# A change to a kernel

A Trainium2 kernel in raw Bass. Each change is traced through the code before it is run; then its result is given, and at the end why.

## The inputs

From the reference program:

~~~python
kernel_name = 'mk_adaln_d2_jaxref_r8_b175e1'
~~~

The reference program's inputs, by name, type and shape:

~~~text
L0_attn_x: float32 [16, 256, 128]
L0_attn_Wq: float32 [128, 128]
L0_attn_bq: float32 [128]
L0_attn_Wk: float32 [128, 128]
L0_attn_bk: float32 [128]
L0_attn_Wv: float32 [128, 128]
L0_attn_bv: float32 [128]
L0_attn_Wo: float32 [128, 128]
L0_attn_bo: float32 [128]
L0_attn_scale: float32 [1]
L0_ffn_router_weight: float32 [32, 128]
L0_ffn_e_score_bias: float32 [32]
L0_ffn_gate_up_proj: float32 [32, 128, 128]
L0_ffn_down_proj: float32 [32, 128, 64]
L0_ffn_shared_gate_w: float32 [128, 128]
L0_ffn_shared_up_w: float32 [128, 128]
L0_ffn_shared_down_w: float32 [128, 128]
L0_c: float32 [16, 128]
L0_wmod: float32 [128, 768]
L1_attn_qkv_w: float32 [384, 128]
L1_attn_qkv_b: float32 [384]
L1_attn_out_w: float32 [128, 128]
L1_attn_out_b: float32 [128]
L1_attn_gate_w: float32 [128, 128]
L1_attn_gate_b: float32 [128]
L1_attn_pos_bias: float32 [38, 16]
L1_attn_scale_embed: float32 [38, 8]
L1_attn_if_gain: float32 [16]
L1_ffn_Wr: float32 [128, 8]
L1_ffn_br: float32 [8]
L1_ffn_W1: float32 [8, 128, 128]
L1_ffn_b1: float32 [8, 128]
L1_ffn_W2: float32 [8, 128, 128]
L1_ffn_b2: float32 [8, 128]
L1_c: float32 [16, 128]
L1_wmod: float32 [128, 768]
~~~

## The kernel

This version passes the check below. Parts that the changes do not touch are left out, as marked.

~~~python
from contextlib import ExitStack
import numpy as np
import concourse.bass as bass
from concourse import mybir
ALU = mybir.AluOpType
ACT = mybir.ActivationFunctionType
AX_X = mybir.AxisListType.X
F32 = mybir.dt.float32
BF16 = mybir.dt.bfloat16
U32 = mybir.dt.uint32
P = 128
B, L, D = 16, 256, 128
T = B * L
NT = T // P
TB = L // P
H, HD = 16, 8
HJ, HG = 4, 4
E0, I0, TOP_K = 32, 64, 6
PAIRS = E0 // 2
E1 = 8
CAP = T // E1
# ... lines 22 to 38 left out
def shape_constants():
    freqs = (THETA ** (-np.arange(0, HD, 2, dtype=np.float32) / HD)).astype(np.float32)
    ang = np.arange(L, dtype=np.float32)[:, None] * freqs
    cos = np.repeat(np.cos(ang), 2, axis=1)
    sin = np.repeat(np.sin(ang), 2, axis=1)
    sin[:, 0::2] *= -1
    q, k = np.arange(P)[:, None], np.arange(P)[None, :]
    later = np.where(k > q, NEG, 0.0).astype(np.float32)
    masks = np.stack([np.tile(later[:, None], (1, 4, 1)), np.tile(later.T[:, None], (1, 4, 1))], 1)
    n = np.arange(L).reshape(TB, P).T[:, :, None]
    early = np.where(n < np.array(ORDER)[None, None, :], NEG, 0.0).astype(np.float32)
    pair = np.zeros((96, PAIRS, P), np.float32)
    for part in range(3):
        for e in range(E0):
            pair[32 * part + e, e // 2, 64 * (e % 2):64 * (e % 2) + 64] = 1
    return {
        "c_ident": np.eye(P, dtype=np.float32),
        "c_cos": np.repeat(cos.T, H, axis=0).astype(np.float32),
        "c_sin": np.repeat(sin.T, H, axis=0).astype(np.float32),
# ... lines 58 to 63 stand in the diff
    }
def build(nc, t, out):
    ctx = ExitStack()
    with ctx:
        def sb(name, shape, dt=F32):
            return ctx.enter_context(nc.sbuf_tensor(name, shape, dt))
        def sem(name):
            return ctx.enter_context(nc.semaphore(name))
        ps = ctx.enter_context(nc.psum_tensor("ps", [P, 8, 512], F32))
        s = {"out": out}
        s["ident"] = sb("ident", [P, P])
        s["identb"] = sb("identb", [P, P], BF16)
        s["x"] = sb("x", [P, NT, D])
# ... lines 77 to 84 left out
def load_stream(nc, s, t, ps, sb, sem):
    x, modT = s["x"], s["modT"]
    with ExitStack() as ctx:
# ... lines 88 to 92 left out
        loaded = ctx.enter_context(nc.semaphore("ls_loaded"))
# ... lines 94 to 98 left out
        def _(sp):
            sp.dma_start(cT[:], t["cT"]).then_inc(loaded, 16)
            sp.dma_start(wm[:], t["wmod"]).then_inc(loaded, 16)
            sp.dma_start(s["ident"][:], t["c_ident"]).then_inc(loaded, 16)
            sp.dma_start(x[:], t["L0_attn_x"].rearrange("b (k p) d -> p (b k) d", p=P)).then_inc(loaded, 16)
        @block.scalar
        def _(act):
            act.wait_ge(loaded, 64)
# ... lines 107 to 116 left out
        def _(v):
            c = Count()
            v.wait_ge(loaded, 64)
            nc.vector.tensor_copy(s["identb"][:], s["ident"][:]).then_inc(dve, c.up())
# ... lines 121 to 127 left out
            for layer in range(2):
                scales, gates = modT[:, layer, 1:6:3, :], modT[:, layer, 2:6:3, :]
                nc.vector.tensor_scalar(scales, scales, 1.0, None, ALU.add).then_inc(dve, c.up())
                nc.vector.tensor_scalar(g1[:, layer], gates, 0.0, 2.0, ALU.is_ge, ALU.mult).then_inc(dve, c.up())
                nc.vector.tensor_scalar(g2[:, layer], gates, -1.0, None, ALU.mult).then_inc(dve, c.up())
# ... lines 133 to 137 left out
                nc.vector.scalar_tensor_tensor(gates, g1[:, layer], -1.0, g2[:, layer], ALU.add, ALU.mult
# ... lines 139 to 157 left out
def attention0(nc, s, t, ps):
    x, modT, ident, identb = s["x"], s["modT"], s["ident"], s["identb"]
# ... lines 160 to 163 left out
    with ExitStack() as ctx:
        def sb(name, shape, dt=F32):
            return ctx.enter_context(nc.sbuf_tensor("a0_" + name, shape, dt))
        def sem(name):
            return ctx.enter_context(nc.semaphore("a0_" + name))
# ... lines 169 to 195 left out
        parts_d = nc.dram_tensor("a0_parts_d", [2 * 3, P, L], BF16).ap()
        nparts_d = nc.dram_tensor("a0_nparts_d", [H, 3, L], BF16).ap()
        loaded, cleared, masks_done = sem("loaded"), sem("cleared"), sem("masks_done")
# ... lines 199 to 207 left out
        d_full, d_read = sem("d_full"), sem("d_read")
# ... lines 209 to 224 left out
        def _(sp):
            sp.dma_start(w[:], t["a0_w"]).then_inc(loaded, 16)
            sp.dma_start(bcol[:], t["a0_b"]).then_inc(loaded, 16)
            sp.dma_start(bvrow[:], t["L0_attn_bv"].partition_broadcast(P)).then_inc(loaded, 16)
            sp.dma_start(scale[:], t["L0_attn_scale"].partition_broadcast(P)).then_inc(loaded, 16)
            sp.dma_start(cosk[:], t["c_cos"]).then_inc(loaded, 16)
            sp.dma_start(sink[:], t["c_sin"]).then_inc(loaded, 16)
            sp.dma_start(maskf[:], t["c_masks"]).then_inc(loaded, 16)
            sp.wait_ge(cleared, 2)
            def spread_parts(b):
# ... lines 235 to 238 left out
                for n, m in RUNS:
                    rows = slice(HD * n, HD * (n + m))
                    one = parts_d[TERMS[n][0]].rearrange("(d h) n -> d (h n)", h=H)
                    sp.dma_start(qs[rows, b.k % 3].rearrange("p h n -> p (h n)"),
                                 one.unsqueeze(0).to_broadcast([m, HD, H * L])).then_inc(spread, 16)
# ... lines 244 to 252 left out
        def _(pool):
            nc.gpsimd.memset(unit[:], 1.0).then_inc(cleared, 1)
            pool.wait_ge(cleared, 2)
            def rstd_of(b):
                pool.wait_ge(stats_done, b.x + 1)
                nc.gpsimd.tensor_tensor(rstd[:], mv[:, :, 1], s["eps"][:, 0:TB], ALU.add).then_inc(rstd_done, 1)
                pool.wait_ge(rstd_done, b.x * 2 + 1)
                nc.gpsimd.tensor_tensor(rstd[:], rstd[:], s["pm5"][:, 0:TB], ALU.pow).then_inc(rstd_done, 1)
            def split_parts(b):
                pool.wait_ge(rotated, b.x * 2 + 2)
                pool.wait_ge(a_read, b.x * A_STEPS + 3)
                nc.gpsimd.tensor_tensor(ra[:], ra[:], rb[:], ALU.add).then_inc(summed, 1)
                pool.wait_ge(summed, b.x * 4 + 1)
                hold(pool, stored, STORE, b, 0)
                nc.gpsimd.tensor_tensor(parts[:, :, 0, :], ra[:], unit[:].unsqueeze(2).to_broadcast([P, 2, L]), ALU.mult).then_inc(summed, 1)
# ... lines 268 to 270 left out
                nc.gpsimd.tensor_tensor(parts[:, :, 1, :], ra[:], unit[:].unsqueeze(2).to_broadcast([P, 2, L]), ALU.mult).then_inc(summed, 1)
# ... lines 272 to 278 left out
        def _(act):
# ... lines 280 to 282 left out
            def exps(g, n):
                def step(b):
# ... lines 285 to 288 left out
                    if n < 2:
                        dst, src = pr[:, g % 2, 2 * n:2 * n + 2, 0:L], ps[:, bank].rearrange("p (j n) -> p j n", j=2)
                    else:
                        dst, src = pr[:, g % 2, :, L:L + P], ps[:, bank].rearrange("p (j n) -> p j n", j=HJ)
                    nc.scalar.activation(dst, src, ACT.Exp).then_inc(exp_done, 1)
# ... lines 294 to 301 left out
            def turned(b):
                act.wait_ge(d_full, b.x * D_STEPS + 3)
                nc.scalar.activation(onT[:], ps[:, 7, 0:L], ACT.Copy).then_inc(d_read, 1)
            def projected(b):
                act.wait_ge(d_full, b.x * D_STEPS + 4)
# ... lines 307 to 314 left out
        def _(pe):
            pe.wait_ge(cleared, 2)
# ... lines 317 to 412 left out
            def turn_outputs(k):
                def step(b):
# ... lines 415 to 421 left out
                    mm.then_inc(d_full, 1)
                return step
            def turn_normal(b):
# ... lines 425 to 428 left out
                mm.then_inc(d_full, 1)
            def project_out(b):
                pe.wait_ge(d_read, b.x * D_STEPS + 3)
                nc.tensor.matmul(ps[:, 7, 0:L], w[:, 5, :], onT[:], start=True, stop=True).then_inc(d_full, 1)
            def turn_back(b):
# ... lines 434 to 436 left out
                mm.then_inc(d_full, 1)
# ... lines 438 to 448 left out
        def _(v):
            nc.vector.memset(ks[32:TOP + 3], 1.0).then_inc(cleared, 1)
            v.wait_ge(loaded, 112)
# ... lines 452 to 476 left out
            def rotate(which):
                def step(b):
# ... lines 479 to 482 left out
                    nc.vector.scalar_tensor_tensor(ra[:, which, :], ps[:, 6, 0:L], bcol[:, 2 * which:2 * which + 1],
                                                   cs[:], ALU.add, ALU.mult).then_inc(rotated, 1)
                    nc.vector.scalar_tensor_tensor(rb[:, which, :], ps[:, 6, L:2 * L],
                                                   bcol[:, 2 * which + 1:2 * which + 2], sn[:],
                                                   ALU.add, ALU.mult).then_inc(a_read, 1)
# ... lines 488 to 495 left out
            def maxima(g, n):
                def step(b):
                    v.wait_ge(m_full, b.x * UN + 3 * g + n + 1)
                    bank = ps[:, (3 * g + n) % 2]
                    if n < 2:
                        dst, src = nmax[:, b.k % 3, 1, 2 * n:2 * n + 2, g], bank.rearrange("p (j n) -> p j n", j=2)
                    else:
                        dst, src = nmax[:, b.k % 3, 0, :, g], bank.rearrange("p (j n) -> p j n", j=HJ)
                    nc.vector.tensor_reduce(dst, src, AX_X, ALU.max, negate=True).then_inc(m_read, 1)
# ... lines 505 to 519 left out
            def divide(k):
                def step(b):
                    oT = ps[:, 7].rearrange("p (g j r) -> p g j r", g=HG, j=HJ)
                    v.wait_ge(d_full, b.x * D_STEPS + 1 + k)
# ... lines 524 to 532 left out
            def residual(b):
                v.wait_ge(d_full, b.x * D_STEPS + 5)
                xs = x[:, bass.ds(b.x * TB, TB), :]
# ... lines 536 to 543 left out
def experts0(nc, s, t, ps):
    x, modT, ident = s["x"], s["modT"], s["ident"]
    NI, K, UNITS = T // MT, MT // P, PAIRS + 1
    HALVES = MT // L
    with ExitStack() as ctx:
        def sb(name, shape, dt=F32):
            return ctx.enter_context(nc.sbuf_tensor("e0_" + name, shape, dt))
        def sem(name):
            return ctx.enter_context(nc.semaphore("e0_" + name))
        wg, wu, wd = sb("wg", [P, UNITS, P]), sb("wu", [P, UNITS, P]), sb("wd", [P, UNITS, D])
        wr = sb("wr", [P, E0])
# ... lines 555 to 567 left out
        loaded, setup = sem("loaded"), sem("setup")
# ... lines 569 to 594 left out
        def _(sp):
            for dst, name in ((wg, "e0_wg"), (wu, "e0_wu"), (wd, "e0_wd"), (wr, "e0_wr"), (pairf, "c_pair")):
                sp.dma_start(dst[:], t[name]).then_inc(loaded, 16)
            sp.dma_start(bias[:], t["L0_ffn_e_score_bias"].partition_broadcast(P)).then_inc(loaded, 16)
        @block.gpsimd
        def _(pool):
            def rstd_of(b):
                pool.wait_ge(stats_done, b.x + 1)
                nc.gpsimd.tensor_tensor(rstd[:], mv[:, :, 1], s["eps"][:, 0:K], ALU.add).then_inc(rstd_done, 1)
# ... lines 604 to 634 left out
        def _(pe):
# ... lines 636 to 675 left out
            def turn_tokens(b):
# ... lines 677 to 679 left out
                for k in range(K):
                    mm = nc.tensor.transpose(ps[:, 1, k * P:(k + 1) * P], y[:, k, :], ident[:])
                mm.then_inc(a_full, 1)
            def route(b):
                pe.wait_ge(a_read, b.x * A + 1)
                for k in range(K):
                    mm = nc.tensor.matmul(ps[:, 1, k * E0:(k + 1) * E0], hT[:, b.k % 2, k * P:(k + 1) * P], wr[:],
                                          start=True, stop=True)
                mm.then_inc(a_full, 1)
            def turn_weights(b):
                pe.wait_ge(a_read, b.x * A + 2)
                pe.wait_ge(comb_done, b.x + 1)
                for k in range(K):
                    mm = nc.tensor.transpose(ps[0:E0, 1, k * P:(k + 1) * P], sel[:, k, :], ident[:])
# ... lines 694 to 697 left out
        def _(v):
            v.wait_ge(loaded, 96)
# ... lines 700 to 702 left out
            wide = [P, K, E0]
            lg = ps[:, 1, 0:K * E0].rearrange("p (k e) -> p k e", e=E0)
            def statistics(b):
                for k in range(K):
                    nc.vector.bn_stats(stat[:, k, :], x[:, bass.ds(b.x * K + k, 1), :].rearrange("p a d -> p (a d)")
                                       ).then_inc(dve, 1)
            def moments(b):
                v.wait_ge(dve, b.x * DVE + 4)
                hold(v, a_read, A, b, 0)
                nc.vector.tensor_copy(cb[:], modT[:, 0, 4, bass.ds(b.x * HALVES, HALVES)])
                nc.vector.tensor_copy(sbb[:], modT[:, 0, 3, bass.ds(b.x * HALVES, HALVES)])
# ... lines 714 to 716 left out
            def normalise(b):
                v.wait_ge(rstd_done, b.x * 2 + 2)
                for k in range(K):
                    n = nc.vector.tensor_scalar(y[:, k, :], x[:, bass.ds(b.x * K + k, 1), :].rearrange("p a d -> p (a d)"),
                                                mv[:, k, 0:1], rstd[:, k:k + 1], ALU.subtract, ALU.mult)
                n.then_inc(y_done, 1)
            def logits(b):
# ... lines 724 to 727 left out
                nc.vector.tensor_tensor(ex[:], lg, mx[:].unsqueeze(2).to_broadcast(wide), ALU.subtract
# ... lines 729 to 731 left out
            def softmax(b):
                c = Count(b.x * DVE + 5)
                v.wait_ge(exp_done, b.x + 1)
                nc.vector.tensor_reduce(den[:], ex[:], AX_X, ALU.add).then_inc(dve, c.up())
# ... lines 736 to 738 left out
                nc.vector.tensor_tensor(rw[:], ex[:], den[:].unsqueeze(2).to_broadcast(wide), ALU.mult
                                        ).then_inc(dve, c.up())
                v.wait_ge(dve, c.now())
                nc.vector.tensor_tensor(cor[:, :, 0:E0], rw[:], bias[:].unsqueeze(1).to_broadcast(wide), ALU.add
# ... lines 743 to 757 left out
            def chosen(b):
# ... lines 759 to 762 left out
                nc.vector.tensor_tensor(sel[:], sel[:], rw[:], ALU.mult).then_inc(dve, c.up())
                v.wait_ge(dve, c.now())
                nc.vector.tensor_reduce(den[:], sel[:], AX_X, ALU.add).then_inc(dve, c.up())
            def weights(b):
# ... lines 767 to 772 left out
                nc.vector.tensor_tensor(sel[:], sel[:], den[:].unsqueeze(2).to_broadcast(wide), ALU.mult
# ... lines 774 to 790 left out
            def hidden(u):
                def step(b):
# ... lines 793 to 796 left out
                    if u == 0:
                        nc.vector.tensor_tensor(hm[:, par], sg[:, par], ps[:, 4 + par], ALU.mult).then_inc(up_done, 1)
# ... lines 799 to 801 left out
                    nc.vector.tensor_tensor(up[:, par], sg[:, par], ps[:, 4 + par], ALU.mult).then_inc(up_done, 1)
                    v.wait_ge(up_done, b.x * UNITS + u + 1)
                    nc.vector.tensor_tensor(hm[:, par], up[:, par], ps[:, 6 + par], ALU.mult).then_inc(hidden_done, 1)
                return step
            def gate(b):
                hold(v, sum_read, 1, b, 0)
                nc.vector.tensor_copy(gb[:], modT[:, 0, 5, bass.ds(b.x * HALVES, HALVES)]).then_inc(gate_done, 1)
            def residual(b):
                v.wait_ge(o_full, b.x + 1)
                xs = x[:, bass.ds(b.x * K, K), :]
                nc.vector.tensor_tensor(xs, xs, ps[:, 1, :].rearrange("p (k d) -> p k d", d=D), ALU.add
                                        ).then_inc(o_read, 1)
            run(v, between([hidden(u) for u in range(UNITS)],
                           [(0, "A", statistics), (1, "A", moments), (2, "A", normalise), (3, "O", residual),
                            (6, "A", logits), (8, "A", softmax), (9, "A", top_eight), (10, "A", replace_six),
                            (11, "A", chosen), (12, "A", weights), (14, "A", split_first), (15, "A", split_rest),
                            (16, "U", gate)]))
def experts1(nc, s, t, ps):
    x, modT, ident = s["x"], s["modT"], s["ident"]
# ... lines 821 to 826 stand in the diff
            return ctx.enter_context(nc.sbuf_tensor("e1_" + name, shape, dt))
        def sem(name):
            return ctx.enter_context(nc.semaphore("e1_" + name))
        w1, w2 = sb("w1", [P, E1, D]), sb("w2", [P, E1, D])
        b1, b2 = sb("b1", [P, E1]), sb("b2", [P, E1, D])
        wr, br = sb("wr", [P, E1]), sb("br", [P, E1])
# ... lines 833 to 839 stand in the diff
        ex, oh, pick = sb("ex", [P, KG, E1]), sb("oh", [P, KG, E1]), sb("pick", [P, KG, E1])
        gate = sb("gate", [P, NT])
# ... lines 842 to 853 stand in the diff
        stats_done, rstd_done, y_done = sem("stats_done"), sem("rstd_done"), sem("y_done")
        t_full, h_done, l_full, b_full = sem("t_full"), sem("h_done"), sem("l_full"), sem("b_full")
# ... lines 856 to 898 stand in the diff
                pool.wait_ge(stats_done, g + 1)
                nc.gpsimd.tensor_tensor(rstd[:], mv[:, :, 1], s["eps"][:, 0:1].to_broadcast([P, KG]), ALU.add
                                        ).then_inc(rstd_done, 1)
                pool.wait_ge(rstd_done, g * 2 + 1)
                nc.gpsimd.tensor_tensor(rstd[:], rstd[:], s["pm5"][:, 0:1].to_broadcast([P, KG]), ALU.pow
                                        ).then_inc(rstd_done, 1)
            def scatter(g):
                pool.wait_ge(slot_done, g + 1)
                pool.wait_ge(hg_done, g + 1)
                if g == 0:
# ... lines 909 to 915 stand in the diff
            for g in range(NG):
# ... lines 917 to 929 stand in the diff
                act.wait_ge(t_full, g + 1)
                if g >= 2:
                    act.wait_ge(b_full, g - 1)
                for k in range(BG):
                    b = g * BG + k
                    a = nc.scalar.activation(hT[:, g % 2, k * L:(k + 1) * L], ps[:, k // 2, (k % 2) * L:(k % 2 + 1) * L],
# ... lines 936 to 940 left out
            def take_slots(e):
                act.wait_ge(xT_full, e + 1)
                if e >= 2:
                    act.wait_ge(u_full, e - 1)
                nc.scalar.activation(xT[:, e % 2], ps[:, e % 2], ACT.Copy).then_inc(xT_done, 1)
            def hidden(e):
                act.wait_ge(u_full, e + 1)
# ... lines 948 to 954 stand in the diff
                exps(g)
                if g + 2 < NG:
                    modulate(g + 2)
            for e in range(E1 + 1):
                if e < E1:
                    take_slots(e)
# ... lines 961 to 963 left out
        def _(pe):
            def turn_tokens(g):
# ... lines 966 to 968 left out
                for k in range(KG):
                    mm = nc.tensor.transpose(ps[:, k // 4, (k % 4) * P:(k % 4 + 1) * P], y[:, k, :], ident[:])
                mm.then_inc(t_full, 1)
            def route(g):
# ... lines 973 to 975 left out
                for k in range(KG):
                    mm = nc.tensor.matmul(ps[:, 4, k * E1:(k + 1) * E1], hT[:, g % 2, k * P:(k + 1) * P], wr[:],
                                          start=True, stop=True)
                mm.then_inc(l_full, 1)
            def turn_hidden(g):
                if g >= 1:
                    pe.wait_ge(hg_done, g)
                for k in range(KG):
                    mm = nc.tensor.transpose(ps[:, 2 + k // 4, (k % 4) * P:(k % 4 + 1) * P],
                                             hT[:, g % 2, k * P:(k + 1) * P], ident[:])
                mm.then_inc(b_full, 1)
            def count(g):
                pe.wait_ge(chosen, g + 1)
                if g >= 1:
                    pe.wait_ge(slot_done, g)
                nc.tensor.matmul(ps[:, 5, 0:KG * E1], upto[:], ohb[:].rearrange("p k e -> p (k e)"),
                                 start=True, stop=False)
# ... lines 993 to 1003 stand in the diff
                if e >= 2:
                    pe.wait_ge(hid_done, e - 1)
                nc.tensor.matmul(ps[:, 2 + e % 2, :], w1[:, e, :], xT[:, e % 2], start=True, stop=True
                                 ).then_inc(u_full, 1)
# ... lines 1008 to 1014 stand in the diff
                mm.then_inc(d_full, 1)
            pe.wait_ge(setup, 1)
            nc.tensor.transpose(ps[0:B, 7, 0:D], modT[:, 1, 5, :], ident[:]).then_inc(gbT_full, 1)
            turn_tokens(0)
            route(0)
# ... lines 1020 to 1026 left out
            for e in range(E1 + 2):
                if e < E1:
                    turn_slots(e)
                if 1 <= e < E1 + 1:
# ... lines 1031 to 1034 left out
        def _(v):
            c, cs = Count(), Count()
            wide = [P, KG, E1]
            def normalise(g):
# ... lines 1039 to 1047 left out
                for k in range(KG):
                    n = nc.vector.tensor_scalar(y[:, k, :], x[:, g * KG + k, :],
                                                mv[:, k, 0:1], rstd[:, k:k + 1], ALU.subtract, ALU.mult)
                n.then_inc(y_done, 1)
            def choose(g):
                gt = gate[:, g * KG:(g + 1) * KG]
                v.wait_ge(l_full, g + 1)
                nc.vector.tensor_tensor(lg[:], ps[:, 4, 0:KG * E1].rearrange("p (k e) -> p k e", e=E1),
                                        br[:].unsqueeze(1).to_broadcast(wide), ALU.add).then_inc(lg_read, 1)
# ... lines 1057 to 1059 left out
                nc.vector.tensor_tensor(ex[:], lg[:], mx[:].unsqueeze(2).to_broadcast(wide), ALU.subtract
                                        ).then_inc(logits_done, 1)
                v.wait_ge(exp_done, g + 1)
                nc.vector.tensor_reduce(den[:], ex[:], AX_X, ALU.add).then_inc(dve, c.up())
# ... lines 1064 to 1066 left out
                nc.vector.tensor_tensor(ex[:], ex[:], den[:].unsqueeze(2).to_broadcast(wide), ALU.mult
# ... lines 1068 to 1071 left out
                nc.vector.tensor_tensor(oh[:], ex[:], gt.unsqueeze(2).to_broadcast(wide), ALU.is_equal
                                        ).then_inc(dve, c.up())
                v.wait_ge(dve, c.now())
                nc.vector.tensor_tensor(oh[:], oh[:], rank[:].unsqueeze(1).to_broadcast(wide), ALU.mult
# ... lines 1076 to 1079 left out
                nc.vector.tensor_tensor(ohx[:, :, 1:].rearrange("p e k -> p k e"), oh[:],
                                        mx[:].unsqueeze(2).to_broadcast(wide), ALU.is_equal).then_inc(dve, c.up())
# ... lines 1082 to 1084 left out
                nc.vector.tensor_copy(ohb[:], ohx[:, :, 1:].rearrange("p e k -> p k e")).then_inc(dve, c.up())
                nc.vector.tensor_tensor_scan(seen[:].rearrange("p e k -> p (e k)"), keep[:].rearrange("p e k -> p (e k)"),
                                             ohx[:].rearrange("p e k -> p (e k)"), 0.0, ALU.mult, ALU.add
                                             ).then_inc(dve, c.up())
                v.wait_ge(dve, c.now())
                nc.vector.tensor_copy(seenb[:], seen[:, :, 0:KG].rearrange("p e k -> p k e")).then_inc(chosen, 1)
# ... lines 1091 to 1100 stand in the diff
                pos = ps[:, 5, 0:KG * E1].rearrange("p (k e) -> p k e", e=E1)
                nc.vector.scalar_tensor_tensor(oh[:], pos, float(CAP), ohx[:, :, 1:].rearrange("p e k -> p k e"),
                                               ALU.is_lt, ALU.mult).then_inc(dve, c.up())
                nc.vector.tensor_tensor(pick[:], pos, base[:].unsqueeze(1).to_broadcast(wide), ALU.add
                                        ).then_inc(dve, c.up())
                v.wait_ge(dve, c.now())
                nc.vector.tensor_tensor(pick[:], pick[:], oh[:], ALU.mult).then_inc(dve, c.up())
                v.wait_ge(dve, c.now())
                nc.vector.tensor_reduce(slotf[:], pick[:], AX_X, ALU.add).then_inc(dve, c.up())
# ... lines 1110 to 1116 stand in the diff
            for e in range(E1):
                nc.vector.memset(rank[:, e:e + 1], float(E1 - e))
                nc.vector.memset(base[:, e:e + 1], float(CAP * e) - FAR).then_inc(dve, c.up())
# ... lines 1120 to 1126 stand in the diff
            v.wait_ge(gbT_full, 1)
            nc.vector.tensor_copy(gbT[:], ps[0:B, 7, 0:D]).then_inc(gbT_done, 1)
            normalise(1)
            for g in range(NG):
                choose(g)
                weigh(g)
# ... lines 1133 to 1157 stand in the diff
    NU = len(UNITS)
    GUNITS = [NU - 3, NU - 2]
    VUNITS = [u for u in range(NU) if u not in GUNITS]
    NG, NV = len(GUNITS), len(VUNITS)
    RING = NU - 1
    W = NO * H
    WK = -(-W // 64) * 64
    INV = float(1.0 / np.sqrt(np.float32(HD)))
    assert NU % 2 == 0
    with ExitStack() as ctx:
        def sb(name, shape, dt=F32):
            return ctx.enter_context(nc.sbuf_tensor("a1_" + name, shape, dt))
        def sem(name):
            return ctx.enter_context(nc.semaphore("a1_" + name))
# ... lines 1172 to 1199 left out
        loaded, setup = sem("loaded"), sem("setup")
# ... lines 1201 to 1203 left out
        d_full, d_read = sem("d_full"), sem("d_read")
# ... lines 1205 to 1208 left out
        biased, max_done, shifted = sem("biased"), sem("max_done"), sem("shifted")
        exp_done = sem("exp_done")
        pv_full, pv_read = sem("pv_full"), sem("pv_read")
        added = sem("added")
# ... lines 1213 to 1217 left out
        def shift(pad, b, o0, n):
            a = pad[:, b.k % 3, PAD - ORDER[o0]:PAD - ORDER[o0] + L]
            return bass.AP(tensor=a.tensor, offset=a.offset, ap=[list(a.ap[0]), [1, n], [1, L]])
# ... lines 1221 to 1239 left out
        def _(sp):
            for dst, name in ((w, "a1_w"), (bcol, "a1_b"), (ifg, "a1_ifg"), (emb, "a1_emb"), (headsum, "c_headsum"),
                              (early, "c_early")):
                sp.dma_start(dst[:], t[name]).then_inc(loaded, 16)
            sp.dma_start(pbr[:], t["a1_pb"].partition_broadcast(P)).then_inc(loaded, 16)
        @block.gpsimd
        def _(pool):
# ... lines 1247 to 1250 left out
            def rstd_of(b):
                pool.wait_ge(stats_done, b.x + 1)
                nc.gpsimd.tensor_tensor(rstd[:], mv[:, :, 1], s["eps"][:, 0:TB], ALU.add).then_inc(rstd_done, 1)
                pool.wait_ge(rstd_done, b.x * 2 + 1)
                nc.gpsimd.tensor_tensor(rstd[:], rstd[:], s["pm5"][:, 0:TB], ALU.pow).then_inc(rstd_done, 1)
            def products(u):
                def step(b):
                    pool.wait_ge(a_read, b.x * A + 2)
                    hold(pool, qk_full, 1, b, 0)
                    for o0, n in runs(UNITS[u]):
                        m = nc.gpsimd.tensor_tensor(prod[:, o0:o0 + n, :],
                                                    q[:, b.k % 3].unsqueeze(1).to_broadcast([P, n, L]),
                                                    shift(kp, b, o0, n), ALU.mult)
                    m.then_inc(prod_g, 1)
                return step
            def add(u):
                def step(b):
                    a = acc[:, b.k % 3]
                    if u < NU:
                        n = len(UNITS[u])
                        pool.wait_ge(pv_read, b.x * NU + u + 1)
                        hold(pool, added, NU + 1, b, u - 1)
                        nc.gpsimd.tensor_tensor(a[:, 0:n], a[:, 0:n], yv[:, (u - 1) % RING, 0:n], ALU.add
                                                ).then_inc(added, 1)
                    else:
                        pool.wait_ge(added, b.x * (NU + 1) + NU - 1)
                        nc.gpsimd.tensor_tensor(a[:, 0:2], a[:, 0:2], a[:, 2:4], ALU.add).then_inc(added, 1)
                        pool.wait_ge(added, b.x * (NU + 1) + NU)
                        nc.gpsimd.tensor_tensor(a[:, 0], a[:, 0], a[:, 1], ALU.add).then_inc(added, 1)
                return step
            run(pool, [("Q", products(GUNITS[0]))] + [("V", add(1)), ("A", rstd_of), ("V", add(2)),
                 ("V", add(3)), ("Q", products(GUNITS[1]))] + [("V", add(u)) for u in range(4, NU + 1)])
        @block.scalar
        def _(act):
# ... lines 1285 to 1312 left out
            def exps(u):
                def step(b):
                    act.wait_ge(shifted, b.x + 1)
                    rows = slice(UNITS[u][0] * H, (UNITS[u][-1] + 1) * H)
                    nc.scalar.activation(pe8[:, :, rows, :],
                                         lg[:].rearrange("p (k w) -> p k w", k=TB)[:, :, rows].unsqueeze(3)
                                         .to_broadcast([P, TB, len(UNITS[u]) * H, HD]), ACT.Exp).then_inc(exp_done, 1)
                return step
            def projected(b):
                act.wait_ge(d_full, b.x * DD + 1)
# ... lines 1323 to 1329 left out
        def _(pe):
# ... lines 1331 to 1380 left out
            def turn_exps(u):
                def step(b):
                    hold(pe, pv_read, NU, b, u - 1)
                    pe.wait_ge(exp_done, b.x * NU + u + 1)
                    for n, o in enumerate(UNITS[u]):
                        for k in range(TB):
                            row = pe8[:, k, o * H:(o + 1) * H, :].rearrange("p h d -> p (h d)")
# ... lines 1388 to 1399 left out
            def project_out(b):
# ... lines 1401 to 1404 left out
                nc.tensor.matmul(ps[:, 7, 0:L], w[:, 4, :], og[:], start=True, stop=True).then_inc(d_full, 1)
            def turn_back(b):
# ... lines 1407 to 1409 left out
                mm.then_inc(d_full, 1)
            run(pe, [("V", turn_exps(0)), ("V", turn_exps(1)), ("Q", head_sums(2)), ("V", turn_exps(2)),
                     ("Q", head_sums(7)), ("V", turn_exps(3)), ("Q", head_sums(3)), ("V", turn_exps(4)),
                     ("D", project_out), ("Q", head_sums(4)), ("V", turn_exps(5)), ("D", turn_back),
# ... lines 1414 to 1419 left out
        def _(v):
            v.wait_ge(loaded, 112)
# ... lines 1422 to 1460 left out
            def logits(b):
# ... lines 1462 to 1470 left out
                nc.vector.tensor_tensor(lg[:], lg[:], pb[:].rearrange("p k w -> p (k w)"), ALU.add
                                        ).then_inc(biased, 1)
            def softmax_shift(b):
                byoffset = lg[:].rearrange("p (k o h) -> p k o h", h=H, k=TB)
                v.wait_ge(biased, b.x + 1)
# ... lines 1476 to 1482 left out
            def weighted(u):
                def step(b):
# ... lines 1485 to 1487 left out
                    dst = yv[:, (u - 1) % RING] if u else acc[:, b.k % 3]
# ... lines 1489 to 1498 left out
            def reciprocals(b):
# ... lines 1500 to 1502 left out
                nc.vector.tensor_copy(denw[:].rearrange("p k (h d) -> p k h d", d=HD),
                                      den[:].unsqueeze(3).to_broadcast([P, TB, H, HD])).then_inc(den_done, 1)
            def gate_over_sums(b):
                v.wait_ge(r_full, b.x + 1)
                v.wait_ge(gs_done, b.x + 1)
                nc.vector.tensor_tensor(gs[:, b.k % 3], gs[:, b.k % 3], ps[:, 7, 0:L], ALU.mult).then_inc(r_read, 1)
            def gated(b):
                v.wait_ge(added, b.x * (NU + 1) + NU + 1)
# ... lines 1511 to 1513 left out
                nc.vector.tensor_tensor(og[:], acc[:, b.k % 3, 0], gs[:, b.k % 3], ALU.mult).then_inc(og_done, 1)
            def residual(b):
                v.wait_ge(d_full, b.x * DD + 2)
                xs = x[:, bass.ds(b.x * TB, TB), :]
# ... lines 1518 to 1576 left out
~~~

## The check

Each version is built for the chip and then run in the instruction-level simulator with its race detector on. The run must end, and the outputs must be finite and agree with the reference within bounds. A version can fail by a data race, a semaphore race, a deadlock, NaN or inf, wrong values, a read of memory that it has not written, or a refusal by the build. The simulator fills memory that was never written with NaN and refuses most reads of bytes that still belong to an earlier tile.

## Change 1, to the kernel above

~~~diff
--- before.py
+++ after.py
@@ -58,6 +58,7 @@
         "c_masks": masks,
         "c_early": early,
         "c_pair": pair,
+        "c_tok": (np.arange(NT)[None, :] * P + np.arange(P)[:, None]).astype(np.float32),
         "c_upto": np.triu(np.ones((P, P), np.float32)),
         "c_headsum": np.pad(np.kron(np.eye(H, dtype=np.float32), np.ones((HD, 1), np.float32)),
                             ((0, 0), (3 * H, 3 * H))),
@@ -821,6 +822,7 @@
     NG, KG = 4, 8
     BG = KG // TB
     SL = CAP // P
+    TOK, ROW = D, 2 * D + 1
     FAR = float(1 << 16)
     with ExitStack() as ctx:
         def sb(name, shape, dt=F32):
@@ -833,7 +835,8 @@
         rank, base = sb("rank", [P, E1]), sb("base", [P, E1])
         uptof, upto, ones = sb("uptof", [P, P]), sb("upto", [P, P], BF16), sb("ones", [P, P], BF16)
         gbT, gbB = sb("gbT", [B, D]), sb("gbB", [P, NT, D])
-        gate2 = sb("gate2", [P, NT, D])
+        tokf, tok = sb("tokf", [P, NT]), sb("tok", [P, E1, SL], U32)
+        empty = sb("empty", [P, ROW])
         stat, mv, rstd = sb("stat", [P, KG, 6]), sb("mv", [P, KG, 2]), sb("rstd", [P, KG])
         y, hT = sb("y", [P, KG, D]), sb("hT", [P, 2, KG * P])
         lg, mx, den = sb("lg", [P, KG, E1]), sb("mx", [P, KG]), sb("den", [P, KG])
@@ -842,12 +845,10 @@
         ohx, keep, seen = sb("ohx", [P, E1, KG + 1]), sb("keep", [P, E1, KG + 1]), sb("seen", [P, E1, KG + 1])
         ohb, seenb = sb("ohb", [P, KG, E1], BF16), sb("seenb", [P, KG, E1], BF16)
         slotf, slot = sb("slotf", [P, KG]), sb("slot", [P, NT], U32)
-        hg = sb("hg", [P, NT, D])
-        back = sb("back", [P, NT, D])
-        xs, xT = sb("xs", [P, 4, SL, D]), sb("xT", [P, 2, CAP])
-        hid, ys = sb("hid", [P, 2, CAP]), sb("ys", [P, 4, SL, D])
-        xs_d = nc.dram_tensor("e1_xs_d", [E1 * CAP, D], F32).ap()
-        ys_d = nc.dram_tensor("e1_ys_d", [E1 * CAP, D], F32).ap()
+        rows = sb("rows", [P, NT, ROW])
+        xs, xT = sb("xs", [P, E1, SL, ROW]), sb("xT", [P, 2, CAP])
+        hid, ys = sb("hid", [P, 2, CAP]), sb("ys", [P, E1, SL, D])
+        xs_d = nc.dram_tensor("e1_xs_d", [E1 * CAP, ROW], F32).ap()
         gb_d = nc.dram_tensor("e1_gb_d", [B, D], F32).ap()
         loaded, setup, cleared, zeroed = sem("loaded"), sem("setup"), sem("cleared"), sem("zeroed")
         gbT_full, gbT_done, gb_stored, gb_loaded = sem("gbT_full"), sem("gbT_done"), sem("gb_stored"), sem("gb_loaded")
@@ -856,43 +857,34 @@
         lg_read, logits_done, exp_done, chosen = sem("lg_read"), sem("logits_done"), sem("exp_done"), sem("chosen")
         counted, slot_done, hg_done = sem("counted"), sem("slot_done"), sem("hg_done")
         scattered, dve, dve_s = sem("scattered"), sem("dve"), sem("dve_s")
-        xs_in = [sem(f"xs_in{e}") for e in range(4)]
+        xs_in = [sem(f"xs_in{e}") for e in range(E1)]
         xT_full, xT_done, u_full, hid_done = sem("xT_full"), sem("xT_done"), sem("u_full"), sem("hid_done")
-        d_full, ys_done = sem("d_full"), sem("ys_done")
-        ys_out = [sem(f"ys_out{e}") for e in range(4)]
-        gathered = [sem(f"gathered{i}") for i in range(8)]
-        scaled, x_done, out_done = sem("scaled"), sem("x_done"), sem("out_done")
+        d_full, biased, ys_done = sem("d_full"), sem("biased"), sem("ys_done")
+        x_out, added = sem("x_out"), sem("added")
         block = ctx.enter_context(nc.Block())
         def row(e):
             return slice(e * CAP, (e + 1) * CAP)
         @block.sync
         def _(sp):
-            for dst, name in ((wr, "L1_ffn_Wr"), (uptof, "c_upto"), (b1, "e1_b1"), (w1, "e1_w1"), (w2, "e1_w2")):
+            for dst, name in ((wr, "L1_ffn_Wr"), (uptof, "c_upto"), (tokf, "c_tok"), (b1, "e1_b1"), (w1, "e1_w1"),
+                              (w2, "e1_w2")):
                 sp.dma_start(dst[:], t[name]).then_inc(loaded, 16)
             sp.dma_start(br[:], t["L1_ffn_br"].partition_broadcast(P)).then_inc(loaded, 16)
             sp.dma_start(b2[:].rearrange("p e d -> p (e d)"),
                          t["L1_ffn_b2"].rearrange("e d -> (e d)").partition_broadcast(P)).then_inc(loaded, 16)
             sp.wait_ge(cleared, 1)
-            sp.dma_start(xs_d.rearrange("(k p) d -> p k d", p=P), back[:]).then_inc(zeroed, 16)
+            sp.dma_start(xs_d.rearrange("(k p) w -> p k w", p=P),
+                         empty[:].unsqueeze(1).to_broadcast([P, NT, ROW])).then_inc(zeroed, 16)
             sp.wait_ge(gbT_done, 1)
             sp.dma_start(gb_d, gbT[:]).then_inc(gb_stored, 16)
             sp.wait_ge(gb_stored, 16)
             for k in range(TB):
                 sp.dma_start(gbB[:].rearrange("p (b k) d -> p k b d", k=TB)[:, k],
                              gb_d.partition_broadcast(P)).then_inc(gb_loaded, 16)
+            sp.dma_start(s["out"].rearrange("b (k p) d -> p (b k) d", p=P), x[:]).then_inc(x_out, 16)
             sp.wait_ge(scattered, NT * 16)
             for e in range(E1):
-                if e >= 4:
-                    sp.wait_ge(xT_full, e - 3)
-                sp.dma_start(xs[:, e % 4], xs_d[row(e)].rearrange("(k p) d -> p k d", p=P)).then_inc(xs_in[e % 4], 16)
-            for e in range(E1):
-                sp.wait_ge(ys_done, e + 1)
-                sp.dma_start(ys_d[row(e)].rearrange("(k p) d -> p k d", p=P), ys[:, e % 4]).then_inc(ys_out[e % 4], 16)
-            out = s["out"].rearrange("b (k p) d -> p (b k) d", p=P)
-            for i in range(8):
-                sp.wait_ge(x_done, i + 1)
-                sp.dma_start(out[:, 4 * i:4 * i + 4], x[:, 4 * i:4 * i + 4]).then_inc(out_done, 16)
-            sp.wait_ge(out_done, 8 * 16)
+                sp.dma_start(xs[:, e], xs_d[row(e)].rearrange("(k p) w -> p k w", p=P)).then_inc(xs_in[e], 16)
         @block.gpsimd
         def _(pool):
             def rstd_of(g):
@@ -909,7 +901,7 @@
                     pool.wait_ge(zeroed, 16)
                 for k in range(g * KG, (g + 1) * KG):
                     nc.gpsimd.indirect_dma_start(
-                        xs_d, bass.IndirectOffsetOnAxis(ap=slot[:, k:k + 1], axis=0), hg[:, k, :], None,
+                        xs_d, bass.IndirectOffsetOnAxis(ap=slot[:, k:k + 1], axis=0), rows[:, k, :], None,
                         bounds_check=E1 * CAP - 1, oob_is_err=False).then_inc(scattered, 16)
             rstd_of(0)
             rstd_of(1)
@@ -917,13 +909,15 @@
                 if g + 2 < NG:
                     rstd_of(g + 2)
                 scatter(g)
-            for e in range(4):
-                pool.wait_ge(ys_out[e], 32)
-            pool.wait_ge(zeroed, 16)
-            for k in range(NT):
-                nc.gpsimd.indirect_dma_start(
-                    back[:, k, :], None, ys_d, bass.IndirectOffsetOnAxis(ap=slot[:, k:k + 1], axis=0),
-                    bounds_check=E1 * CAP - 1, oob_is_err=False).then_inc(gathered[k // 4], 16)
+            pool.wait_ge(x_out, 16)
+            out = s["out"].rearrange("b l d -> (b l) d")
+            for e in range(E1):
+                pool.wait_ge(ys_done, e + 1)
+                for k in range(SL):
+                    nc.gpsimd.indirect_dma_start(
+                        out, bass.IndirectOffsetOnAxis(ap=tok[:, e, k:k + 1], axis=0), ys[:, e, k, :], None,
+                        bounds_check=T - 1, oob_is_err=False, compute_op=ALU.add).then_inc(added, 16)
+            pool.wait_ge(added, NT * 16)
         @block.scalar
         def _(act):
             def modulate(g):
@@ -948,7 +942,7 @@
                 if e >= 2:
                     act.wait_ge(d_full, e - 1)
                 nc.scalar.activation(hid[:, e % 2], ps[:, 2 + e % 2], ACT.Relu, bias=b1[:, e:e + 1]).then_inc(hid_done, 1)
-            act.wait_ge(loaded, 112)
+            act.wait_ge(loaded, 128)
             modulate(0)
             modulate(1)
             for g in range(NG):
@@ -993,11 +987,11 @@
                 nc.tensor.matmul(ps[:, 5, 0:KG * E1], ones[:], seenb[:].rearrange("p k e -> p (k e)"),
                                  start=False, stop=True).then_inc(counted, 1)
             def turn_slots(e):
-                pe.wait_ge(xs_in[e % 4], 16 * (e // 4 + 1))
+                pe.wait_ge(xs_in[e], 16)
                 if e >= 2:
                     pe.wait_ge(xT_done, e - 1)
                 for k in range(SL):
-                    mm = nc.tensor.transpose(ps[:, e % 2, k * P:(k + 1) * P], xs[:, e % 4, k, :], ident[:])
+                    mm = nc.tensor.transpose(ps[:, e % 2, k * P:(k + 1) * P], xs[:, e, k, 0:D], ident[:])
                 mm.then_inc(xT_full, 1)
             def up(e):
                 pe.wait_ge(xT_done, e + 1)
@@ -1008,7 +1002,7 @@
             def down(e):
                 pe.wait_ge(hid_done, e + 1)
                 if e >= 2:
-                    pe.wait_ge(ys_done, e - 1)
+                    pe.wait_ge(biased, e - 1)
                 for k in range(SL):
                     mm = nc.tensor.matmul(ps[:, 6 + e % 2, k * P:(k + 1) * P], hid[:, e % 2, k * P:(k + 1) * P],
                                           w2[:, e, :], start=True, stop=True)
@@ -1091,10 +1085,14 @@
                 nc.vector.tensor_copy(ohx[:, :, 0], seen[:, :, KG]).then_inc(dve, c.up())
             def weigh(g):
                 v.wait_ge(b_full, g + 1)
+                if g == 0:
+                    v.wait_ge(gb_loaded, 32)
                 for k in range(2):
                     at = slice(g * KG + 4 * k, g * KG + 4 * k + 4)
-                    n = nc.vector.tensor_tensor(hg[:, at, :], ps[:, 2 + k, :].rearrange("p (k d) -> p k d", d=D),
-                                                gate[:, at].unsqueeze(2).to_broadcast([P, 4, D]), ALU.mult)
+                    wide = gate[:, at].unsqueeze(2).to_broadcast([P, 4, D])
+                    nc.vector.tensor_tensor(rows[:, at, TOK + 1:], gbB[:, at], wide, ALU.mult)
+                    n = nc.vector.tensor_tensor(rows[:, at, 0:D], ps[:, 2 + k, :].rearrange("p (k d) -> p k d", d=D),
+                                                wide, ALU.mult)
                 n.then_inc(hg_done, 1)
             def place(g):
                 v.wait_ge(counted, g + 1)
@@ -1110,7 +1108,9 @@
                 v.wait_ge(dve, c.now())
                 nc.vector.tensor_scalar(slot[:, g * KG:(g + 1) * KG], slotf[:], FAR, None, ALU.add
                                         ).then_inc(slot_done, 1)
-            nc.vector.memset(back[:], 0.0).then_inc(cleared, 1)
+            nc.vector.memset(empty[:, 0:TOK], 0.0)
+            nc.vector.memset(empty[:, TOK:TOK + 1], float(T))
+            nc.vector.memset(empty[:, TOK + 1:], 0.0).then_inc(cleared, 1)
             nc.vector.memset(ones[:], 1.0)
             nc.vector.memset(ohx[:], 0.0)
             nc.vector.memset(keep[:], 1.0)
@@ -1120,7 +1120,8 @@
             v.wait_ge(dve, c.now())
             nc.vector.memset(keep[:, :, 0], 0.0).then_inc(dve, c.up())
             v.wait_ge(dve, c.now())
-            v.wait_ge(loaded, 112)
+            v.wait_ge(loaded, 128)
+            nc.vector.tensor_copy(rows[:, :, TOK], tokf[:])
             nc.vector.tensor_copy(upto[:], uptof[:]).then_inc(setup, 1)
             v.wait_ge(setup, 1)
             normalise(0)
@@ -1133,25 +1134,14 @@
                 if g + 2 < NG:
                     normalise(g + 2)
                 place(g)
-            v.wait_ge(gb_loaded, 32)
-            for i in range(8):
-                at = slice(4 * i, 4 * i + 4)
-                n = nc.vector.tensor_tensor(gate2[:, at], gbB[:, at], gate[:, at].unsqueeze(2).to_broadcast([P, 4, D]),
-                                            ALU.mult)
-            n.then_inc(scaled, 1)
             for e in range(E1):
+                v.wait_ge(xs_in[e], 16)
+                nc.vector.tensor_copy(tok[:, e], xs[:, e, :, TOK])
                 v.wait_ge(d_full, e + 1)
-                if e >= 4:
-                    v.wait_ge(ys_out[e % 4], 16)
-                nc.vector.tensor_tensor(ys[:, e % 4], ps[:, 6 + e % 2, :].rearrange("p (k d) -> p k d", d=D),
-                                        b2[:, e].unsqueeze(1).to_broadcast([P, SL, D]), ALU.add).then_inc(ys_done, 1)
-            v.wait_ge(scaled, 1)
-            for i in range(8):
-                at = slice(4 * i, 4 * i + 4)
-                v.wait_ge(gathered[i], 64)
-                nc.vector.tensor_tensor(back[:, at], back[:, at], gate2[:, at], ALU.mult).then_inc(scaled, 1)
-                v.wait_ge(scaled, 2 + i)
-                nc.vector.tensor_tensor(x[:, at], x[:, at], back[:, at], ALU.add).then_inc(x_done, 1)
+                nc.vector.tensor_tensor(ys[:, e], ps[:, 6 + e % 2, :].rearrange("p (k d) -> p k d", d=D),
+                                        b2[:, e].unsqueeze(1).to_broadcast([P, SL, D]), ALU.add).then_inc(biased, 1)
+                v.wait_ge(biased, e + 1)
+                nc.vector.tensor_tensor(ys[:, e], ys[:, e], xs[:, e, :, TOK + 1:], ALU.mult).then_inc(ys_done, 1)
 def attention1(nc, s, t, ps):
     x, modT, ident = s["x"], s["modT"], s["ident"]
     UNITS = [list(range(a, min(a + 4, NO))) for a in range(0, NO, 4)]
~~~

### Trace

1. The diff, in order.
 - `c_tok`, a [128, 32] fp32 constant.
 - `TOK, ROW = D, 2 * D + 1`, that is 128 and 257.
 - `gate2`, `hg`, `back` and `ys_d` go. `tokf`, `tok`, `empty` and `rows` arrive, and `xs`, `ys` and `xs_d` change shape.
 - Semaphores: `xs_in` grows to 8; `ys_out`, `gathered`, `scaled`, `x_done` and `out_done` go; `biased`, `x_out` and `added` come.
 - sync: one more load, the fill of `xs_d` from `empty`, a plain store of `x` to `out`, and eight loads of `xs`.
 - gpsimd: the scatter source becomes `rows`, and 32 accumulating scatters into `out` replace the gathers.
 - scalar waits for `loaded` 128. PE changes `turn_slots` and `down`. vector changes the memsets, `weigh`, the token copy and the expert tail.

2. Constant and layout. `c_tok[p, k] = k*128 + p`. The store `"b (k p) d -> p (b k) d"` puts token b*256 + k*128 + p at column 2b + k, so column c and partition p hold token 128c + p. For c = 31, p = 127 both give 4095, matching the rows of `"b l d -> (b l) d"`.

3. Space. CAP = 512 and SL = 4. Added: `rows` 32*257*4 = 32896, `xs` 8*4*257*4 = 32896, `ys` 16384, `empty` 1028, `tokf` and `tok` 256, in all 83460 bytes. Removed: three buffers of 16384 plus 8192 and 8192, in all 65536. Growth is 17924 bytes. The printed buffers of this block, with `x`, come to roughly 150 KiB, far from the roughly 208 KiB usable.

4. Does `loaded` reach 128? The loop has six entries, plus `br` and `b2`: eight DMAs, 128. Both printed waits ask for 128, the full count, so no partial completion can satisfy them.

5. Is every byte of `xs_d` written before it is read? The three memsets cover columns 0:128, 128:129 and 129:257 of `empty`, disjoint, and the last increments `cleared`. The earlier memsets sit ahead of it in the same strict FIFO. The fill covers 128*32 = 4096 rows of 257, equal to E1*CAP. Its source repeats with step 0, which is legal; the destination names each element once. `scatter(0)` waits for `zeroed` 16 before overwriting.

6. Are all columns of `rows` written before the scatter? Column 128 comes from `tensor_copy(rows[:, :, TOK], tokf[:])` after `loaded`. `weigh(g)` writes 129:257 and 0:128 for columns 8g..8g+7 in two groups of four, and the last instruction increments `hg_done`. The pool waits for `hg_done` g+1 and `slot_done` g+1. At g = 3 that covers columns 24..31. Later writes by `weigh(g+1)` touch other columns than those the in-flight scatters read. The local name `wide` in `weigh` shadows only inside that function, so `choose` keeps its own.

7. Can the new `gb_loaded` wait in `weigh(0)` lock up? The vector engine increments `gbT_done` before `normalise(1)` and `choose(0)`. Sync needs only `cleared`, `gbT_done` and `gb_stored` before issuing the two `gbB` loads, giving 32. PE transposes the gate after `setup`, which precedes the vector wait on `gbT_full`. None of these waits depends on `weigh`, so the chain is acyclic.

8. `xs` loads. Sync waits for `scattered` 512 = 32*16, then loads each expert into its own slice with its own semaphore. The removed `xT_full` wait protected reuse of four slots, and no slot is now reused. PE waits for `xs_in[e]` 16 and transposes `xs[:, e, k, 0:D]`, fp32 128 by 128. The vector engine waits on the same semaphore before reading columns 128 and 129:257. Trips e = 0, 4 and 7 each see one increment of 16.

9. PSUM reuse. `down(e)` writes bank 6 + e%2 and waits for `biased` e-1. For e = 2 that is 1, meaning the bias add of expert 0 has read bank 6; for e = 7 it is 6, expert 5 and bank 7. The multiply after it reads only SBUF, so the earlier release is sound. Bank 7's first use by `gbT` was read long before the scatters completed.

10. Vector tail. The bias add writes `ys[:, e]`, `v.wait_ge(biased, e + 1)` closes the same-engine read after write, and the multiply writes in place with equal start and steps. The `tok` copy has no increment: can the pool read it early? It is ahead of the bias add and of the multiply carrying `ys_done`, with the bias completion awaited between. The Trainium skill states that the Vector queue is strict FIFO, so `ys_done` e+1 comes after the copy. fp32 to uint32 of integers up to 4096 is exact.

11. Store of `x`, then adds. In the printed lines of this block `x` is now only read, by `normalise` and the store. The pool's `wait_ge(x_out, 16)` is the full count of one DMA, so the base values have landed in `out` before any accumulate. Reads of `x` by both parties do not conflict.

12. Could two accumulates meet on one row? They are all in flight together, 8*4 = 32 of them, and the Trainium skill (DMA page) warns that an accumulate beside another access of the same bytes loses data, also for repeated indices in one DMA. Each token has one `slot` entry, hence is scattered once and its number appears in at most one row of `xs_d`. Unused rows carry 4096, above `bounds_check=T - 1`, with `oob_is_err=False`, so they write nothing. The rows touched are therefore disjoint within and between DMAs. A detector that took an indirect target as the whole tensor would be a risk, but the 32 unordered scatters into `xs_d` have that same form. The accumulate issues from gpsimd, the software path it requires, with fp32 on both sides.

13. Values. The old result was x + (down + b2) * (gb * gate). The new `ys` is (down + b2) * (gbB * gate), added to x. Dropped tokens kept `back` = 0 and now get no add, so both give x. A row of 257 fp32 is contiguous in source and destination, so the index multiplies a 257-element row consistently.

14. End of run. `added` reaches 32*16 = 512 and the pool waits for it. `x_out` and `zeroed` are waited on too, so no output write is left in flight.

15. Weighing. No fault is met on the printed lines. The riskiest new access is the set of unordered accumulates into `out`; unique token numbers, the 4096 sentinel with the bounds check, and `pool.wait_ge(x_out, 16)` close it. What remains is how the detector treats read-modify-write through an index. The forecast is a pass.

Verdict before the run: it passes the check (chance of passing: 83 in 100).

### Result

The version passed the check. It also gave the right result on a Trainium2 chip.

## Why change 1 passed

A near version produced NaN or inf:

~~~text
NonfiniteError: e1_xs_d has 26368 nan elements, 20.038910505836576%
~~~

From that version to this one:

~~~diff
--- before.py
+++ after.py
@@ -837,5 +837,5 @@
         gbT, gbB = sb("gbT", [B, D]), sb("gbB", [P, NT, D])
         tokf, tok = sb("tokf", [P, NT]), sb("tok", [P, E1, SL], U32)
-        empty = sb("empty", [P, TOK + 1])
+        empty = sb("empty", [P, ROW])
         stat, mv, rstd = sb("stat", [P, KG, 6]), sb("mv", [P, KG, 2]), sb("rstd", [P, KG])
         y, hT = sb("y", [P, KG, D]), sb("hT", [P, 2, KG * P])
@@ -874,6 +874,6 @@
                          t["L1_ffn_b2"].rearrange("e d -> (e d)").partition_broadcast(P)).then_inc(loaded, 16)
             sp.wait_ge(cleared, 1)
-            sp.dma_start(xs_d.rearrange("(k p) w -> p k w", p=P)[:, :, 0:TOK + 1],
-                         empty[:].unsqueeze(1).to_broadcast([P, NT, TOK + 1])).then_inc(zeroed, 16)
+            sp.dma_start(xs_d.rearrange("(k p) w -> p k w", p=P),
+                         empty[:].unsqueeze(1).to_broadcast([P, NT, ROW])).then_inc(zeroed, 16)
             sp.wait_ge(gbT_done, 1)
             sp.dma_start(gb_d, gbT[:]).then_inc(gb_stored, 16)
@@ -1109,6 +1109,7 @@
                 nc.vector.tensor_scalar(slot[:, g * KG:(g + 1) * KG], slotf[:], FAR, None, ALU.add
                                         ).then_inc(slot_done, 1)
-            nc.vector.memset(empty[:, 0:D], 0.0)
-            nc.vector.memset(empty[:, D:], float(T)).then_inc(cleared, 1)
+            nc.vector.memset(empty[:, 0:TOK], 0.0)
+            nc.vector.memset(empty[:, TOK:TOK + 1], float(T))
+            nc.vector.memset(empty[:, TOK + 1:], 0.0).then_inc(cleared, 1)
             nc.vector.memset(ones[:], 1.0)
             nc.vector.memset(ohx[:], 0.0)
~~~

The new scatter fills only the rows of `xs_d` that chosen tokens claim, yet `sp.dma_start(xs[:, e], xs_d[row(e)]...)` loads all 512 rows of an expert, each 257 wide. Every column of an unclaimed row therefore needs an earlier write. The line that gives it is the store of `empty[:].unsqueeze(1).to_broadcast([P, NT, ROW])` into the whole of `xs_d`, with `memset(empty[:, TOK + 1:], 0.0)` supplying the last 128 columns.

The near version stored only `[:, :, 0:TOK + 1]`, 129 columns. The message fits exactly: 26368 = 206 * 128, and 26368 / (512 * 257) = 20.0389 %. So the load that stopped was likely one expert's block with 206 unclaimed rows, whose gate columns were still NaN.

The deciding rule is the check's: memory never written holds NaN. Those rows carry token 4096, which `bounds_check=T - 1` drops. By the code, their garbage would not reach `out` on a chip; the near version was not run there.

The adds into `out` hold because `pool.wait_ge(x_out, 16)` orders them after the base store, and because each token number should occur once. The DMA page warns that overlapping accumulates lose additions. The passing version gave the right result on the chip.

The trace in hindsight. The forecast was right. Step 5 decided it: 128*32 = 4096 rows of 257 are filled, with all three column ranges of `empty` set, and `zeroed` is awaited before the scatter.

Step 12 is false in "all in flight together, 8*4 = 32 of them": `pool.wait_ge(ys_done, e + 1)` stands before each expert's four, so only four share a release and 32 is an upper bound. Its answer does not depend on that, since the rows are disjoint.

The claim in step 12 that each token is scattered at most once, to its own row, rests partly on left-out lines of `choose`; `place` is printed in full. The space estimate in step 3 also omits buffers not printed. The result settles the doubt in step 15 about the detector and indexed accumulates.

To carry over. When a scattered row gains columns and the table is later loaded whole, check that the initial fill covers every new column of the rows no index claims, even if their results are later dropped.
